# A change to a kernel

A Trainium2 kernel in raw Bass. Each change is traced through the code before it is run; then its result is given, and at the end why.

## The inputs

The reference program's inputs, by name, type and shape:

~~~text
x: float32 [8, 256, 128]
ctx_768: float32 [8, 256, 96]
L0_xattn_W_Q: float32 [128, 128]
L0_xattn_W_K: float32 [96, 128]
L0_xattn_W_V: float32 [96, 128]
L0_xattn_W_O: float32 [128, 128]
L0_xattn_ln_lat_g: float32 [128]
L0_xattn_ln_lat_b: float32 [128]
L0_xattn_ln_in_g: float32 [96]
L0_xattn_ln_in_b: float32 [96]
L0_ffn_W_r: float32 [128, 128]
L0_ffn_W_k: float32 [128, 128]
L0_ffn_W_v: float32 [128, 128]
L0_ffn_mu_r: float32 [128]
L0_ffn_mu_k: float32 [128]
L1_xattn_Wq: float32 [128, 128]
L1_xattn_bq: float32 [128]
L1_xattn_Wk: float32 [96, 128]
L1_xattn_bk: float32 [128]
L1_xattn_Wv: float32 [96, 128]
L1_xattn_bv: float32 [128]
L1_xattn_W1: float32 [128, 256]
L1_xattn_b1: float32 [256]
L1_xattn_W2: float32 [256, 128]
L1_xattn_b2: float32 [128]
L1_ffn_router_w: float32 [8, 128]
L1_ffn_w_gate: float32 [8, 256, 128]
L1_ffn_w_up: float32 [8, 256, 128]
L1_ffn_w_down: float32 [8, 128, 256]
L2_xattn_Wq: float32 [128, 128]
L2_xattn_bq: float32 [128]
L2_xattn_Wk: float32 [96, 128]
L2_xattn_bk: float32 [128]
L2_xattn_Wv: float32 [96, 128]
L2_xattn_bv: float32 [128]
L2_xattn_Wo: float32 [128, 128]
L2_xattn_bo: float32 [128]
L2_ffn_ln_g: float32 [128]
L2_ffn_ln_b: float32 [128]
L2_ffn_rW: float32 [128, 8]
L2_ffn_rb: float32 [8]
L2_ffn_W1: float32 [8, 128, 256]
L2_ffn_b1: float32 [8, 256]
L2_ffn_W2: float32 [8, 256, 128]
L2_ffn_b2: float32 [8, 128]
L3_xattn_ln1_g: float32 [128]
L3_xattn_ln1_b: float32 [128]
L3_xattn_ln2_g: float32 [96]
L3_xattn_ln2_b: float32 [96]
L3_xattn_Wq: float32 [128, 128]
L3_xattn_bq: float32 [128]
L3_xattn_Wk: float32 [96, 128]
L3_xattn_bk: float32 [128]
L3_xattn_Wv: float32 [96, 128]
L3_xattn_bv: float32 [128]
L3_xattn_Wo: float32 [128, 128]
L3_xattn_bo: float32 [128]
L3_ffn_gate_w: float32 [8, 128]
L3_ffn_w1: float32 [8, 128, 128]
L3_ffn_w2: float32 [8, 128, 128]
L3_ffn_w3: float32 [8, 128, 128]
L3_ffn_w1s: float32 [1, 128, 128]
L3_ffn_w2s: float32 [1, 128, 128]
L3_ffn_w3s: float32 [1, 128, 128]
~~~

## The kernel

This version passes the check below. Parts that the changes do not touch are left out, as marked.

~~~python
from contextlib import ExitStack
import concourse.bass as bass
from concourse import mybir
import numpy as np
F32 = mybir.dt.float32
BF16 = mybir.dt.bfloat16
ALU = mybir.AluOpType
ACT = mybir.ActivationFunctionType
AX = mybir.AxisListType.X
P = 128
B = 8
T = 256
D = 128
C = 96
NT = B * T // P
EPS = 1e-5
NBLK = 4
BLK = B * T // NBLK
BT = BLK // P
E = 8
HEADS = {"att0": 8, "att1": 16, "att2": 8}
SLOTS = {
    "att0": [(0, 0), (0, 1), (1, 0), (1, 1), (0, 2), (2, 0)],
    "att1": [(0, 0), (0, 1), (1, 0), (1, 1), (0, 2), (2, 0), (1, 2), (2, 1), (2, 2)],
    "att2": [(0, 0), (0, 1), (1, 0), (1, 1), (0, 2), (2, 0)],
}
TWO_ONES = float(np.array([0x3F803F80], np.uint32).view(np.float32)[0])
MAXROW = 96
PACKS = {
    "consts": [("ident", 128), ("index", 8)],
    "att0": [("wq", 128), ("wk", 128), ("wv", 128), ("xg", 1), ("xb", 1), ("cg", 1), ("cb", 1), ("wo", 128)],
    "ffn0": [("wr", 128), ("wk", 128), ("wv", 128), ("mur", 1), ("muk", 1)],
    "att1": [("wq", 128), ("wk", 128), ("wv", 128), ("bq", 1), ("bk", 1), ("bv", 256),
             ("w1", 256), ("b1", 2), ("w2", 256), ("bo", 128)],
    "moe1": [("router", 8), ("wg", 2048), ("wu", 2048), ("wd", 2048)],
# ... lines 36 to 40 left out
}
STAGES = [s for s in PACKS if s != "consts"]
ATT = ("att0", "att1", "att2")
FLOWS = {"att0": ("att0", "att1"), "att2": ("att2",)}
EARLY = ("att2", 0)
EARLY_BEATS = [(), (), (), (0, 1), (2, 3), (4, 5), (6,), (7,)]
MOE = ("moe1", "moe2", "moe3")
ROW_BEATS = {8: [1, 2, 3, 4, 4, 5, 5, 6], 16: [1 + u for u in range(16)]}
MAX_CHAIN = {8: (0, 2, 2), 16: (0, 3, 3)}
RING = 8
GROUP = 4
STRIP = P // GROUP
REGIONS = 2
COL_BEAT = {8: 3, 16: 6}
GROUP_LAG = 5
VALUE_BEAT = 4
NORM_BEAT = {8: 4, 16: 7}
PLACE_BEAT = {8: 5, 16: 7}
MIX_BEATS = {"stats": (5, 5), "rstd": (6, 6), "norm": (7, 10), "turn": (3, 5), "turned": (4, 6), "rk": (6, 10), "gate": (7, 11),
             "gated": (5, 6), "mixed": (6, 7)}
CHAIN = ("turn", "finish", "turn_o", "ot", "proj", "hid", "proj2", "residual")
CHAIN_BEATS = {8: (1, 2, 4, 5, 6, None, None, 7), 16: (1, 2, 4, 5, 6, 7, 9, 10)}
H = HEADS
PER_BATCH = {s: (1, 8) for s in ATT}
PER_MIX = {"ffn0": (1, 8)}
ALL_ATT = {s: (1, 8) for s in (*ATT, "att3")}
AT_ONCE = ("moe1", "moe2", "att3", "moe3")
GROUPS = (range(0, NT - BT), range(NT - BT, NT))
ROUTE_STEPS = {"moe1": 20, "moe2": 21, "moe3": 17}
NORM_GROUPS = {s: (2, 1) for s in AT_ONCE}
EVENTS = {
    "stats_taken": {**PER_BATCH, **NORM_GROUPS},
    "moments_ready": {**PER_BATCH, **NORM_GROUPS},
    "var_ready": {**PER_BATCH, **NORM_GROUPS},
    "rstd_ready": {**PER_BATCH, **NORM_GROUPS},
    "z_ready": {**PER_BATCH, **{s: (4, 1) for s in AT_ONCE}},
    "zt_psum": {**PER_BATCH, **{s: (4, 1) for s in AT_ONCE}, "att3": (8, 1)},
# ... lines 78 to 87 left out
    "proj_psum": ALL_ATT,
    "xb_ready": {s: (1, 8) for s in ("att1", "att2", "att3")},
    "qk0_ready": PER_BATCH, "qkrest_ready": PER_BATCH, "qk1_ready": PER_BATCH, "qk2_ready": PER_BATCH,
    "rows_psum": {s: (H[s], 8) for s in ATT},
    "max_done": {s: (H[s], 8) for s in ATT},
# ... lines 93 to 95 left out
    "maxt_ready": PER_BATCH,
    "cols_psum": {s: (H[s], 8) for s in ATT},
    "exp_ready": {s: (H[s], 8) for s in ATT},
    "av_done": {s: (H[s] // GROUP, 8) for s in ATT},
    "nd_ready": {s: (REGIONS, 8) for s in ATT},
    "nd_psum": PER_BATCH,
    "den_read": PER_BATCH,
    "hid_psum": {"att1": (1, 8)},
    "hid_ready": {"att1": (1, 8)},
    "mix_stats_taken": PER_MIX,
    "mix_moments_ready": PER_MIX,
# ... lines 107 to 142 left out
class Counts:
    def __init__(self):
        self.base = {}
        for name, stages in EVENTS.items():
            total = 0
            for s in STAGES:
                self.base[name, s] = total
                per, steps = stages.get(s, (0, 0))
                total += per * steps
    def done(self, name, stage, b, k=None):
        if stage == "att1" and isinstance(b, int) and b < 0:
            stage, b = "att0", b + B
        per, steps = EVENTS[name][stage]
        base = self.base[name, stage]
        k = per - 1 if k is None else k
        if isinstance(b, int):
            if b < 0 or (b == 0 and k < 0 and stage != "att1"):
                return base
            if b >= steps:
                return base + per * steps
        return b * per + (base + k + 1)
def build(nc, args, out):
    counts = Counts()
    done = counts.done
    with ExitStack() as ctx:
        def sb(name, shape, dt=F32):
            return ctx.enter_context(nc.sbuf_tensor(name, shape, dt))
        sem = {name: ctx.enter_context(nc.semaphore(name)) for name in EVENTS}
        loaded = {name: ctx.enter_context(nc.semaphore(f"loaded_{name}"))
                  for name in (*PACKS, "x0", "ctx0", "x", "ctx", "ctxt")}
        stack_in = [ctx.enter_context(nc.semaphore(f"stack_in{i}")) for i in range(3)]
        maxrow_in = [ctx.enter_context(nc.semaphore(f"maxrow_in{i}")) for i in range(3)]
        const_ready = ctx.enter_context(nc.semaphore("const_ready"))
        maxrow_ones = ctx.enter_context(nc.semaphore("maxrow_ones"))
        rows_padded = ctx.enter_context(nc.semaphore("rows_padded"))
        values_padded = ctx.enter_context(nc.semaphore("values_padded"))
        wt_out = ctx.enter_context(nc.semaphore("wt_out"))
        scale_in = [ctx.enter_context(nc.semaphore(f"scale_in{i}")) for i in range(2)]
        stored = ctx.enter_context(nc.semaphore("stored"))
        x_sb = sb("x_sb", [P, NT, D])
        ctx_sb = sb("ctx_sb", [P, NT, C])
        ctxt_sb = sb("ctxt_sb", [C, B * T])
        cols = {s: sum(n for _, n in PACKS[s]) for s in PACKS}
        pack = {s: sb(f"pack_{s}", [P, cols[s]]) for s in PACKS if s not in MOE}
        moe_pack = sb("pack_moe", [P, max(cols[s] for s in MOE)])
        for s in MOE:
            pack[s] = moe_pack
        def par(stage, name, rows=P):
            at = 0
            for n, w in PACKS[stage]:
                if n == name:
                    return pack[stage][0:rows, at:at + w]
                at += w
            raise KeyError(name)
# ... lines 197 to 208 left out
        qk_rest = sb("qk_rest", [P, 2, T])
        qk_parts = sb("qk_parts", [P, 6, T], BF16)
        values = {n: sb(f"values{n}", [P, 3, 2, n, STRIP]) for n in (8, 16)}
        stack = [sb(f"stack{i}", [P, 16, 2, T], BF16) for i in range(3)]
        negmax_of = [sb(f"negmax{i}", [P, 2, 16]) for i in range(2)]
        negmax = negmax_of[0]
# ... lines 215 to 230 left out
        ht = sb("ht", [P, 2, 2, BLK])
        late = stack[0][:, :, :, :].rearrange("p h a t -> p (h a t)").bitcast(F32).rearrange("p (n t) -> p n t", t=BLK)
        scale_sb, zs = late[:, 0:2, :], late[:, 2:4, :]
        mix_w = {n: sb(f"mix_w{n}", [P, 2, P]) for n in ("wk", "wr")}
# ... lines 235 to 246 left out
        scratch = nc.dram_tensor("weights_t", (E, B * T), F32, kind="Internal").ap()
        ps = ctx.enter_context(nc.psum_tensor("ps", [P, 8, 512], F32))
        TURN, SIDE = 4, 7
        AV, ND = 5, 6
        def sub_heads(s):
            return H[s] // (GROUP * REGIONS)
        def turned_view(s):
            return ps[:, ND, :].rearrange("p (t h w) -> p t h w", t=2, w=STRIP // sub_heads(s))
        def row_beats(s):
            return ROW_BEATS[H[s]]
        def max_chain(link):
            return lambda s: [row_beats(s)[-1] + MAX_CHAIN[H[s]]["split turn copy".split().index(link)]]
        def head_number(s, a, u):
            return B * sum(H[t] for t in ATT[:ATT.index(s)]) + a * H[s] + u
        def slot(s, a, u):
            return head_number(s, a, u) % RING
        def wait_ring(eng, s, a, u):
            g = head_number(s, a, u) - RING
            if g >= 0:
                eng.wait_ge(sem["av_done"], g // GROUP + 1)
        def buf(s, b):
            return (B * ATT.index(s) + b) % 3
        def batch_at(flow, g):
            stages = FLOWS[flow]
            last = B * len(stages)
            if g < 0:
                return stages[0], g
            return (stages[g // B], g % B) if g < last else (stages[-1], B + g - last)
        def steps_of(flow):
            last = B * len(FLOWS[flow])
            at = lambda g: batch_at(flow, g)
            for g in range(last + 4):
                p, m, a, d, n = (at(g - lag) for lag in (0, 1, 2, 3, -1))
                heads = max([H[s] for s, b in (m, a, d) if valid(b)], default=8)
                yield g - last, heads, p, m, a, d, n
        def heads_at(flow, tail):
            return next((step[1] for step in steps_of(flow) if step[0] == tail), 0)
        def due(flow, step, u, role, beats):
            tail, total = step[0], B * len(FLOWS[flow])
            lag, at = "pmad".index(role), 0
            for back in range(3):
                if back:
                    at += heads_at(flow, tail - back)
                s, b = batch_at(flow, tail + total - lag - back)
                if not valid(b):
                    continue
                for i, k in enumerate(beats(s)):
                    if k == at + u and (back == 0 and k < step[1] or back and at <= k):
                        yield s, b, i
        def group_beats(s):
            return [GROUP * j + COL_BEAT[H[s]] + GROUP_LAG for j in range(H[s] // GROUP)]
        def column_beats(s):
            return [COL_BEAT[H[s]] + u for u in range(H[s])]
        def chain(link):
            def beats(s):
                k = CHAIN_BEATS[H[s]][CHAIN.index(link)]
                return [] if k is None or (s != "att1" and link in ("hid", "proj2")) else [region_beats(s)[-1] + k - H[s]]
            return beats
        def region_beats(s):
            per = H[s] // GROUP // REGIONS
            return [k + 1 for k in group_beats(s)[per - 1::per]]
        def mix_step(flow, g):
            return [b if flow == "att0" and valid(b) else None for b in (g - 4, g - 5, g - 6)]
        def logits_at(s, tiles):
            bank = SIDE if tiles[0] in GROUPS[1] else 1 if s == "moe3" else 5
            return ps[:, bank, tiles[0] * E:(tiles[-1] + 1) * E]
        def turn_bank(s, i):
            return (0, 1, 0, 6)[i] if s in MOE else (6, SIDE, 6, 6)[i]
        def qk_bank(s, p):
            return 6 if s == EARLY[0] and p <= 1 else TURN
        def turn_event(s, i):
            return 4 if s == "att3" and i == 3 else i
        def context_event(i):
            return 4 + i if i else 3
        def wt_bank(s, i):
            return (2, 3, SIDE, SIDE)[i] if s == "moe3" else SIDE
        def mix_at(what, heads):
            return MIX_BEATS[what][heads == 16]
        def batch_before(s, b, back):
            n = B * ATT.index(s) + b - back
            return (ATT[n // B], n % B) if n >= 0 else None
        def valid(b):
            return 0 <= b < B
        def wait(eng, name, stage, b, k=None):
            value = done(name, stage, b, k)
            if isinstance(value, int) and value <= 0:
                return
            eng.wait_ge(sem[name], value)
        def before(stage):
            names = [s for s in STAGES if s != "ffn0"]
            return names[names.index(stage) - 1] if names.index(stage) else None
        def after(stage):
            return STAGES[STAGES.index(stage) + 1]
        def wait_x(eng, stage):
            prev = before(stage)
            if prev:
                eng.wait_ge(sem["x_updated"], done("x_updated", prev, 99))
        def uses(s, b):
            return [st for st in ATT for i in range(B)
                    if buf(st, i) == buf(s, b) and (ATT.index(st), i) <= (ATT.index(s), b)]
        def stack_total(s, b):
            return sum(16 * len(SLOTS[st]) for st in uses(s, b))
        def maxrow_total(s, b):
            return 16 * len(uses(s, b))
        block = ctx.enter_context(nc.Block())
        @block.sync
        def _(sp):
            xin = args["x"].rearrange("(n p) d -> p n d", p=P)
            cin = args["ctx"].rearrange("(n p) d -> p n d", p=P)
            sp.dma_start(x_sb[:, 0:2, :], xin[:, 0:2, :]).then_inc(loaded["x0"], 16)
            sp.dma_start(ctx_sb[:, 0:2, :], cin[:, 0:2, :]).then_inc(loaded["ctx0"], 16)
            for s in ("consts", "att0"):
                sp.dma_start(pack[s][:, :], args[s]).then_inc(loaded[s], 16)
            sp.dma_start(x_sb[:, 2:, :], xin[:, 2:, :]).then_inc(loaded["x"], 16)
            sp.dma_start(ctx_sb[:, 2:, :], cin[:, 2:, :]).then_inc(loaded["ctx"], 16)
            for s in ("ffn0", "att1"):
                sp.dma_start(pack[s][:, :], args[s]).then_inc(loaded[s], 16)
            sp.dma_start(ctxt_sb[:, :], args["ctxt"]).then_inc(loaded["ctxt"], 16)
            for s in ("moe1", "att2", "att3"):
                sp.dma_start(pack[s][:, 0:cols[s]], args[s]).then_inc(loaded[s], 16)
            for flow in FLOWS:
                for g, heads, (s, p), (sm, m), (sa, a), (sd, d), (sn, n) in steps_of(flow):
                    if valid(p):
                        nh, dh, i = H[s], D // H[s], buf(s, p)
                        if s == "att1" and p < 3:
                            sp.wait_ge(rows_padded, p + 1)
                        wait(sp, "cols_psum", s, p - 3)
                        for j, (qa, kc) in enumerate(SLOTS[s]):
                            if j == 0:
                                wait(sp, "qk0_ready", s, p)
                            if j == 1:
                                wait(sp, "qk1_ready", s, p)
                            if j == 4:
                                wait(sp, "qk2_ready", s, p)
                            sp.dma_start(stack[i][j * dh:(j + 1) * dh, 0:nh, :, :],
                                         qk_parts[:, qa:3 + kc + 1:3 + kc - qa, :]).then_inc(stack_in[i], 16)
                    if (s, p) == EARLY:
                        sp.wait_ge(sem["x_updated"], done("x_updated", "moe1", 99))
                        sp.dma_start(pack["moe2"][:, 0:cols["moe2"]], args["moe2"]).then_inc(loaded["moe2"], 16)
                    if valid(m):
                        wait(sp, "maxt_ready", sm, m)
                        wait(sp, "cols_psum", sm, m - 3)
                        i = buf(sm, m)
                        sp.dma_start(stack[i][MAXROW:MAXROW + 3, 0:H[sm], 0, :], maxt[0:3 * H[sm], :])\
                            .then_inc(maxrow_in[i], 16)
            sp.wait_ge(sem["x_updated"], done("x_updated", "moe2", 99))
            sp.dma_start(pack["moe3"][:, 0:cols["moe3"]], args["moe3"]).then_inc(loaded["moe3"], 16)
            def spread(first, last):
                at = slice(first * BLK, (last + 1) * BLK)
                wait(sp, "wt_ready", "moe3", 0, last)
                sp.dma_start(scratch[:, at], wt[:, at]).then_inc(wt_out, 16)
            spread(0, NBLK - 2)
            sp.wait_ge(wt_out, 16)
            def store(blk):
                wait(sp, "x_updated", "moe3", blk)
                sp.dma_start(out.rearrange("(n p) d -> p n d", p=P)[:, blk * BT:(blk + 1) * BT, :],
                             x_sb[:, blk * BT:(blk + 1) * BT, :]).then_inc(stored, 16)
# ... lines 404 to 419 left out
        def _(dve):
# ... lines 421 to 425 left out
            def take_stats(s, n, context):
                if n < 2 and s == "att0":
                    dve.wait_ge(loaded["x" if n else "x0"], 16)
                    dve.wait_ge(loaded["ctx" if n else "ctx0"], 16)
                if n == 0 and s == "att2":
                    wait(dve, "x_updated", before(s), NBLK - 2, E - 1)
                if s == "att1":
                    wait(dve, "mixed", "ffn0", n)
                wait(dve, "rstd_ready", s, n - 1)
# ... lines 435 to 457 left out
            def stats_all(s, g, tiles):
                if tiles[-1] == NT - 1:
                    wait_x(dve, s)
                elif before(s) in MOE:
                    wait(dve, "x_updated", before(s), tiles[-1] // BT, E - 1)
                else:
                    wait(dve, "x_updated", before(s), tiles[-1] // 2)
                wait(dve, "rstd_ready", before(s), 99)
                for t in tiles:
                    last = dve.bn_stats(stats[:, t, :], x_sb[:, t, :])
                last.then_inc(sem["stats_taken"], 1)
                moments_all(s, g, tiles)
            def moments_all(s, g, tiles):
                wait(dve, "stats_taken", s, 0, g)
                for t in tiles:
                    last = dve.bn_aggr(moments[:, t, :], stats[:, t, :])
                last.then_inc(sem["moments_ready"], 1)
            def apply_all(s, g, tiles):
                wait(dve, "moments_ready", s, 0, g)
                wait(dve, "rstd_ready", s, 0, g)
                wait(dve, "zt_psum", before(s), 99)
                for t in tiles:
                    last = dve.tensor_scalar(z[:, t, :], x_sb[:, t, :], moments[:, t, 0:1], rstd[:, 0, t:t + 1],
                                             ALU.subtract, ALU.mult)
                    if t % 4 == 3:
                        last.then_inc(sem["z_ready"], 1)
            def plus_norm(s, g):
                tiles = GROUPS[g]
                wait(dve, "zt_psum", s, 0, tiles[-1] // BT)
                for t in tiles:
                    last = dve.tensor_scalar(z[:, t, :], x_sb[:, t, :], moments[:, t, 0:1], rstd[:, 1, t:t + 1],
                                             ALU.subtract, ALU.mult)
                last.then_inc(sem["x_plus"], 1)
                wait(dve, "x_plus", s, 0, g)
                for t in range(tiles[0], tiles[-1], BT):
                    last = dve.tensor_tensor(x_sb[:, t:t + BT, :], x_sb[:, t:t + BT, :], z[:, t:t + BT, :], ALU.add)
            def finish(s, d):
                nh, dh = H[s], D // H[s]
                wait(dve, "nd_psum", s, d)
                dve.reciprocal(rden[:, :, 0:nh], turned_view(s)[:, :, :, dh]).then_inc(sem["den_read"], 1)
                wait(dve, "den_read", s, d)
                wait(dve, "ot_psum", s, d - 1)
                dve.tensor_tensor(o[:, :, :].rearrange("p t (h c) -> p t h c", h=nh), turned_view(s)[:, :, :, 0:dh],
                                  rden[:, :, 0:nh].unsqueeze(3).to_broadcast([P, 2, nh, dh]), ALU.mult)\
                    .then_inc(sem["o_ready"], 1)
            def residual(s, d):
                bias = s != "att0"
                wait(dve, "proj_psum", s, d)
                if bias:
                    wait(dve, "xb_ready", s, d)
                base = xb[:, :, :] if bias else x_sb[:, 2 * d:2 * d + 2, :]
                dve.tensor_tensor(x_sb[:, 2 * d:2 * d + 2, :],
                                  ps[:, ND, 2 * D:4 * D].rearrange("p (t c) -> p t c", t=2), base, ALU.add)\
                    .then_inc(sem["x_updated"], 1)
            def place_values(s, p):
                nh, dh = H[s], D // H[s]
                wait(dve, "v_psum", s, p)
                wait(dve, "av_done", s, p - 3)
                dve.wait_ge(values_padded, 3)
                vp = ps[:, SIDE, 0:2 * D].rearrange("p (t h c) -> p t h c", t=2, h=nh)
                n, w = sub_heads(s), STRIP // sub_heads(s)
                to = values[nh][:, buf(s, p), :, :, :]
                wide = "p t (r i j) c -> p (t r) i j c"
                if n > 1:
                    bv = par(s, "bv").rearrange("p (t r i j c) -> p (t r) i j c", t=2, r=REGIONS, i=n, j=GROUP)
                    for i in range(n):
                        last = dve.tensor_tensor(to.rearrange(wide, i=n, j=GROUP)[:, :, i, :, i * w:i * w + dh],
                                                 vp.rearrange(wide, i=n, j=GROUP)[:, :, i, :, :], bv[:, :, i, :, :], ALU.add)
                elif s != "att0":
                    bv = par(s, "bv").rearrange("p (h c) -> p h c", h=nh).unsqueeze(1).to_broadcast([P, 2, nh, dh])
                    last = dve.tensor_tensor(to[:, :, :, 0:dh], vp, bv, ALU.add)
                else:
                    last = dve.tensor_copy(to[:, :, :, 0:dh], vp)
                last.then_inc(sem["v_ready"], 1)
            def beat(flow, step, u):
                tail, heads, (s, p), (sm, m), (sa, a), (sd, d), (sn, n) = step
                total, nxt = B * len(FLOWS[flow]), after(FLOWS[flow][-1])
                f, f1, f2 = mix_step(flow, tail + total)
                if u == 0 and valid(n):
                    take_stats(sn, n, sn == "att0")
                if u == mix_at("stats", heads) and f is not None:
                    mix_take_stats(f)
                for st, b, h in due(flow, step, u, "m", row_beats):
                    wait(dve, "rows_psum", st, b, h)
                    if h == 0:
                        before_b = batch_before(st, b, 2)
                        wait(dve, "max_ready", *before_b) if before_b else None
                    dve.tensor_reduce(negmax_of[b % 2][:, :, h:h + 1].rearrange("p t h -> p (t h)"),
                                      ps[:, h % 2, :].rearrange("p (t k) -> p t k", t=2),
                                      AX, ALU.max, negate=True).then_inc(sem["max_done"], 1)
                for st, b, _ in due(flow, step, u, "d", chain("finish")):
                    finish(st, b)
                if valid(p) and u == 1:
                    wait(dve, "qk_ready", s, p)
                    if total + tail > 0 or flow == "att2":
                        prev_s, prev_b = (s, p - 1) if p else (ATT[ATT.index(s) - 1], B - 1)
                        dve.wait_ge(stack_in[buf(prev_s, prev_b)], stack_total(prev_s, prev_b))
                    dve.tensor_copy(qk_parts[:, 0:6:3, :], qk[:, :, :]).then_inc(sem["qk0_ready"], 1)
                if f is not None and u == mix_at("norm", heads):
                    mix_apply_norm(f)
                if valid(p) and u == PLACE_BEAT[heads]:
                    place_values(s, p)
                if f2 is not None and u == mix_at("gated", heads):
                    wait(dve, "val_ready", "ffn0", f2)
                    wait(dve, "mixed", "ffn0", f2 - 1)
                    wait(dve, "gate_ready", "ffn0", f2)
                    dve.scalar_tensor_tensor(out=gv, in0=tanh, scalar=1.0, in1=val, op0=ALU.add, op1=ALU.mult)\
                        .then_inc(sem["gated"], 1)
                for st, b, _ in due(flow, step, u, "d", chain("residual")):
                    residual(st, b)
                if valid(n) and u == NORM_BEAT[heads]:
                    apply_norm(sn, n, sn == "att0")
                if tail == 1 and u == 6:
                    stats_all(nxt, 0, GROUPS[0])
                if tail == 2 and u == 1:
                    apply_all(nxt, 0, GROUPS[0])
            def attention(flow):
# ... lines 575 to 577 left out
                if (first, 0) != EARLY:
                    take_stats(first, 0, first == "att0")
                    apply_norm(first, 0, first == "att0")
                total = B * len(FLOWS[flow])
                for step in steps_of(flow):
                    tail, heads, (s, p), (sm, m), (sa, a), (sd, d), (sn, n) = step
# ... lines 584 to 590 left out
            def mix_take_stats(f):
                s = "ffn0"
                wait(dve, "x_updated", "att0", f)
                wait(dve, "mix_rstd_ready", s, f - 1)
                for t in range(2):
                    last = dve.bn_stats(mix_stats[:, t, :], x_sb[:, 2 * f + t, :])
                last.then_inc(sem["mix_stats_taken"], 1)
                wait(dve, "mix_stats_taken", s, f)
                for t in range(2):
                    last = dve.bn_aggr(mix_moments[:, t, :], mix_stats[:, t, :])
                last.then_inc(sem["mix_moments_ready"], 1)
            def mix_apply_norm(f):
                s = "ffn0"
                wait(dve, "mix_rstd_ready", s, f)
                wait(dve, "mix_moments_ready", s, f)
                wait(dve, "mix_zt_psum", s, f - 1)
                for t in range(2):
                    last = dve.tensor_scalar(z[:, 2 + t, :], x_sb[:, 2 * f + t, :], mix_moments[:, t, 0:1],
                                             mix_rstd[:, t:t + 1], ALU.subtract, ALU.mult)
                last.then_inc(sem["mix_z_ready"], 1)
            def scale_mix_weights():
                dve.wait_ge(loaded["ffn0"], 16)
                for n, mu in (("wk", "muk"), ("wr", "mur")):
                    last = dve.tensor_scalar(mix_w[n][:, 1, :], par("ffn0", n), par("ffn0", mu), None, ALU.mult)
                last.then_inc(sem["mix_scaled"], 1)
                wait(dve, "mix_scaled", "ffn0", 0, 0)
                for n in ("wk", "wr"):
                    last = dve.tensor_tensor(mix_w[n][:, 0, :], par("ffn0", n), mix_w[n][:, 1, :], ALU.subtract)
                last.then_inc(sem["mix_scaled"], 1)
# ... lines 620 to 666 left out
            def router_of(s, g):
                ts = slice(GROUPS[g][0], GROUPS[g][-1] + 1)
                n = len(GROUPS[g])
                def chain(ins):
                    k = steps_taken.get(s, 0)
                    ins.then_inc(sem["route_steps"], 1)
                    wait(dve, "route_steps", s, 0, k)
                    steps_taken[s] = k + 1
                def over(a):
                    return a.unsqueeze(2).to_broadcast([P, n, E])
                return (chain, over, index8.unsqueeze(1).to_broadcast([P, n, E]), lg[:, ts, :],
                        [r[:, ts, :] for r in rt], [r[:, ts] for r in rs], weights[:, ts, :])
            def route_logits(s, g):
                chain, over, idx, lgg, rtg, rsg, wg = router_of(s, g)
                lp = logits_at(s, GROUPS[g]).rearrange("p (n e) -> p n e", e=E)
                wait(dve, "logits_psum", s, 0, g)
                if s == "moe2":
                    rb = par(s, "rb").unsqueeze(1).to_broadcast([P, len(GROUPS[g]), E])
                    chain(dve.tensor_tensor(lgg, lp, rb, ALU.add))
                else:
                    chain(dve.tensor_copy(lgg, lp))
                chain(dve.tensor_reduce(rsg[0], lgg, AX, ALU.max))
                dve.tensor_tensor(rtg[0], lgg, over(rsg[0]), ALU.subtract).then_inc(sem["route_exp_in"], 1)
# ... lines 690 to 720 left out
            def add_bias_of_block(i):
                s = "moe2"
                wait(dve, "bias_psum", s, 0, i)
                wait(dve, "x_updated", s, 0, i + 2)
                xs = x_sb[:, i * BT:(i + 1) * BT, :]
                dve.tensor_tensor(xs, xs, ps[:, 6, :].rearrange("p (t c) -> p t c", t=BT), ALU.add)\
                    .then_inc(sem["bias_added"], 1)
                wait(dve, "bias_added", s, 0, i)
            def beside_first_block(s, e):
                if e == 1:
                    if s == "moe2":
                        plus_norm(s, 1)
                    route_logits(s, 1)
                if e == 3:
                    route_pick(s, 1)
                if e == 4:
                    route_weights(s, 1)
                if s == "moe2" and e >= 4:
                    add_bias_of_block(e - 4)
            def mul_h(s, blk, i):
                wait(dve, "gate_done", s, blk, i)
                wait(dve, "y_psum", s, blk, i - 2)
                dve.tensor_tensor(ht[:, i % 2, 0, :], ps[:, 2 * (i % 2) + 1, :], gated[:, i % 2, :], ALU.mult)\
                    .then_inc(sem["h_ready"], 1)
            def add_y(s, blk, e):
                wait(dve, "y_psum", s, blk, e)
                wait(dve, "x_updated", s, blk, e - 1)
                for t in range(BT):
                    xt = x_sb[:, bass.ds(blk * BT + t, 1), :].rearrange("p a d -> p (a d)")
                    w = weights[:, bass.ds(blk * BT + t, 1), e:e + 1].rearrange("p a d -> p (a d)")
                    last = dve.scalar_tensor_tensor(out=xt, in0=ps[:, 4 + e % 2, t * D:(t + 1) * D],
                                                    scalar=w, in1=xt, op0=ALU.mult, op1=ALU.add)
                last.then_inc(sem["x_updated"], 1)
            def beside_last_block(e):
                first = EARLY[0]
                if e == 0:
                    dve.wait_ge(loaded[first], 16)
                    take_stats(first, 0, False)
                if e == 1:
                    apply_norm(first, 0, False)
                for u in EARLY_BEATS[e]:
                    beat(first, next(steps_of(first)), u)
# ... lines 763 to 832 left out
        def _(pool):
# ... lines 834 to 862 left out
            def add_bias(s, d):
                wait(pool, "mixed", "ffn0", 99) if s == "att1" and d == B - 1 else None
                wait(pool, "x_updated", s, d - 1)
                bo = par(s, "bo").unsqueeze(1).to_broadcast([P, 2, D])
                pool.tensor_tensor(xb[:, :, :], x_sb[:, 2 * d:2 * d + 2, :], bo, ALU.add).then_inc(sem["xb_ready"], 1)
            def split_max(s, m):
                nh = H[s]
                wait(pool, "max_done", s, m)
                wait(pool, "maxt_psum", s, m - 1)
                parts = [negmax_parts[:, :, j * nh:(j + 1) * nh] for j in range(3)]
                whole, rest = negmax_of[m % 2][:, :, 0:nh], negmax_rest[:, :, 0:nh]
                pool.tensor_copy(parts[0], whole).then_inc(sem["max_split"], 1)
                wait(pool, "max_split", s, m, 0)
                pool.tensor_tensor(rest, whole, parts[0], ALU.subtract).then_inc(sem["max_split"], 1)
                wait(pool, "max_split", s, m, 1)
                pool.tensor_copy(parts[1], rest).then_inc(sem["max_split"], 1)
                wait(pool, "max_split", s, m, 2)
                pool.tensor_tensor(parts[2], rest, parts[1], ALU.subtract).then_inc(sem["max_ready"], 1)
            def pad_values():
                for nh in values:
                    to = values[nh][:, :, :, :, :].rearrange("p b t h c -> p (b t) h c")
                    pool.memset(to, 0.0).then_inc(values_padded, 1)
                pool.wait_ge(values_padded, 2)
                for s in ("att0", "att1"):
                    n, dh = sub_heads(s), D // H[s]
                    for i in range(n):
                        for b in range(3):
                            to = values[H[s]][:, b, :, :, :].rearrange("p t (r i j) c -> p (t r) i j c", i=n, j=GROUP)
                            at = i * (STRIP // n) + dh
                            last = pool.memset(to[:, :, i, :, at:at + 1], 1.0)
                last.then_inc(values_padded, 1)
            def attention(flow):
# ... lines 895 to 897 left out
                pad_values() if first == "att0" else None
                total = B * len(FLOWS[flow])
                for tail, heads, (s, p), (sm, m), (sa, a), (sd, d), (sn, n) in steps_of(flow):
                    f, f1, f2 = mix_step(flow, tail + total)
                    if valid(d) and d == 0:
                        pool.wait_ge(loaded[sd], 16)
                    for u in range(heads):
# ... lines 905 to 911 left out
                            wait(pool, "mix_var_ready", "ffn0", f)
                            pool.tensor_tensor(mix_rstd[:, :], mix_var[:, :], neghalf[:, 0, 0:2], ALU.pow)\
                                .then_inc(sem["mix_rstd_ready"], 1)
                        if u == 1 and valid(p):
                            wait(pool, "qk0_ready", s, p)
                            pool.tensor_tensor(qk_rest[:, :, :], qk[:, :, :], qk_parts[:, 0:6:3, :], ALU.subtract)\
                                .then_inc(sem["qkrest_ready"], 1)
                        if u == 2 and valid(p):
                            wait(pool, "qkrest_ready", s, p)
                            pool.tensor_copy(qk_parts[:, 1:6:3, :], qk_rest[:, :, :]).then_inc(sem["qk1_ready"], 1)
                            wait(pool, "qk1_ready", s, p)
                            pool.tensor_tensor(qk_parts[:, 2:6:3, :], qk_rest[:, :, :], qk_parts[:, 1:6:3, :],
                                               ALU.subtract).then_inc(sem["qk2_ready"], 1)
                        if u == 3 and valid(d) and sd != "att0":
                            add_bias(sd, d)
                        if u == 5 and valid(p) and s == "att1" and p < 3:
                            wait(pool, "cols_psum", s, p - 3)
                            pool.memset(stack[buf(s, p)][0:MAXROW, 0:8, 1, :].bitcast(F32), 0.0).then_inc(rows_padded, 1)
                        for st, b, _ in due(flow, (tail, heads), u, "m", max_chain("split")):
                            split_max(st, b)
                        if u == mix_at("mixed", heads) and f2 is not None:
                            wait(pool, "gated", "ffn0", f2)
                            xs = x_sb[:, 2 * f2:2 * f2 + 2, :]
                            pool.tensor_tensor(xs, xs, gv.rearrange("p (t c) -> p t c", t=2), ALU.add)\
                                .then_inc(sem["mixed"], 1)
                    if tail == 1:
                        make_rstd_all(nxt, 0, GROUPS[0])
                    if f1 is not None:
                        wait(pool, "gate_ready", "ffn0", f1)
                        wait(pool, "val_psum", "ffn0", f1 - 1)
                        pool.tensor_tensor(kact, krelu, krelu, ALU.mult).then_inc(sem["kact_ready"], 1)
            for s in STAGES:
                if s in FLOWS:
                    attention(s)
                if s in ("ffn0", *ATT):
                    continue
                pool.wait_ge(loaded[s], 16)
# ... lines 949 to 957 left out
        def _(act):
            act.wait_ge(const_ready, 1)
            def copy_turned(s, p):
                wait(act, "zt_psum", s, p)
                wait(act, "qk_psum", s, p - 1)
                dst = zt[:, 0, 1:1 + T]
                if s == "att0":
                    wait(act, "v_psum", s, p - 1)
                    nc.scalar.activation(dst, ps[:, TURN, 0:T], ACT.Identity, bias=par(s, "xb"), scale=par(s, "xg"))
                    last = nc.scalar.activation(ct[:, 0, :], ps[0:C, TURN, T:2 * T], ACT.Identity, bias=par(s, "cb", C),
                                                scale=par(s, "cg", C))
                else:
                    last = nc.scalar.activation(dst, ps[:, qk_bank(s, p), 0:T], ACT.Copy)
                last.then_inc(sem["zt_ready"], 1)
# ... lines 972 to 984 left out
            def fill_stacks(i):
                rows = stack[i][64:MAXROW, 8:16, :, :].rearrange("p h a t -> p (h a t)").bitcast(F32)
                nc.scalar.activation(rows, zt[64:MAXROW, 0, 0:1].to_broadcast([MAXROW - 64, 8 * T]), ACT.Copy)
                ones = stack[i][MAXROW:MAXROW + 3, :, 1, :].bitcast(F32)
                half = neghalf[MAXROW:MAXROW + 3, 0, 0:1].unsqueeze(2).to_broadcast([3, 16, T // 2])
                nc.scalar.activation(ones, half, ACT.Copy, scale=-2.0 * TWO_ONES).then_inc(maxrow_ones, 1)
            def beat(flow, step, u):
                tail, heads, (s, p), (sm, m), (sa, a), (sd, d), (sn, n) = step
                total, nxt = B * len(FLOWS[flow]), after(FLOWS[flow][-1])
                f, f1, f2 = mix_step(flow, tail + total)
                if tail == 2 and u == 4:
# ... lines 996 to 1014 left out
                for st, b, h in due(flow, step, u, "a", column_beats):
                    i = slot(st, b, h)
                    scale = float(D // H[st]) ** -0.5
                    wait(act, "cols_psum", st, b, h)
                    wait_ring(act, st, b, h)
                    nc.scalar.activation(exps[:, i, :], ps[:, 2 + h % 2, :], ACT.Exp, scale=scale)\
# ... lines 1021 to 1070 left out
            def copy_max(s, m):
                wait(act, "maxt_psum", s, m)
                if (s, m) != ("att0", 0):
                    prev_s, prev_b = (s, m - 1) if m else (ATT[ATT.index(s) - 1], B - 1)
                    act.wait_ge(maxrow_in[buf(prev_s, prev_b)], maxrow_total(prev_s, prev_b))
                rows = 3 * H[s]
                nc.scalar.activation(maxt[0:rows, :], ps[0:rows, SIDE, T:T + T // 2].bitcast(BF16), ACT.Copy)\
                    .then_inc(sem["maxt_ready"], 1)
            def route_exp(s, g):
                ts = slice(GROUPS[g][0], GROUPS[g][-1] + 1)
                wait(act, "route_exp_in", s, 0, g)
                nc.scalar.activation(lg[:, ts, :], rt[0][:, ts, :], ACT.Exp).then_inc(sem["route_exp"], 1)
            def copy_weights(s, i):
                wait(act, "wt_psum", s, 0, i)
                nc.scalar.activation(wt[:, i * BLK:(i + 1) * BLK], ps[0:E, wt_bank(s, i), :], ACT.Copy)\
                    .then_inc(sem["wt_ready"], 1)
# ... lines 1087 to 1142 left out
            def beside_last_block(e):
                first = EARLY[0]
                if e == 2:
                    act.wait_ge(loaded[first], 16)
                    copy_turned(first, 0)
                for u in EARLY_BEATS[e]:
                    beat(first, next(steps_of(first)), u)
                if e == E - 1:
                    copy_turned(first, 1)
# ... lines 1152 to 1195 left out
        def _(pe):
            pe.wait_ge(const_ready, 1)
            def turn(s, p):
                wait(pe, "z_ready", s, p)
                for t in range(2):
                    last = pe.transpose(ps[:, qk_bank(s, p), t * P:(t + 1) * P], z[:, t, :], ident)
                if s == "att0":
                    for t in range(2):
                        last = pe.transpose(ps[0:C, TURN, T + t * P:T + (t + 1) * P], ctx_sb[:, 2 * p + t, :], ident)
                last.then_inc(sem["zt_psum"], 1)
            def turn_all(s, chunks=range(4)):
                for i in chunks:
                    wait(pe, "z_ready", s, 0, i)
                    if i == 2:
                        wait(pe, "zt_ready", s, 0, 0)
                    for t in range(4):
                        last = pe.transpose(ps[:, turn_bank(s, i), t * P:(t + 1) * P], z[:, 4 * i + t, :], ident)
                    last.then_inc(sem["zt_psum"], 1)
            def logits(s, g):
                pe.wait_ge(loaded[s], 16)
                wait(pe, "zt_ready", s, 0, GROUPS[g][-1] // 4)
                for t in GROUPS[g]:
                    last = pe.matmul(logits_at(s, [t]), zt[:, t // 2, 1 + (t % 2) * P:1 + (t % 2 + 1) * P],
                                     par(s, "router"), start=True, stop=True)
                last.then_inc(sem["logits_psum"], 1)
            def turn_weights(s, i):
                wait(pe, "weights_ready", s, 0, 0 if i < NBLK - 1 else 1)
                if i and wt_bank(s, i) == wt_bank(s, i - 1):
                    wait(pe, "wt_ready", s, 0, i - 1)
                for t in range(BT):
                    last = pe.transpose(ps[0:E, wt_bank(s, i), t * P:(t + 1) * P], weights[:, i * BT + t, :], ident)
                last.then_inc(sem["wt_psum"], 1)
            def biases(s, i):
                wait(pe, "wt_ready", s, 0, i)
                wait(pe, "bias_added", s, 0, i - 1) if i else wait(pe, "zt_ready", s, 0)
                for t in range(BT):
                    last = pe.matmul(ps[:, 6, t * D:(t + 1) * D], wt[:, (i * BT + t) * P:(i * BT + t + 1) * P],
                                     par(s, "b2", E), start=True, stop=True)
                last.then_inc(sem["bias_psum"], 1)
# ... lines 1235 to 1250 left out
                    biases(s, e - 4)
                if s == "moe3" and e == 5:
                    turn_weights(s, NBLK - 1)
            def turn_o(s, d, bank):
                wait(pe, "o_ready", s, d)
                for t in range(2):
                    last = pe.transpose(ps[:, bank, t * P:(t + 1) * P], o[:, t, :], ident)
                last.then_inc(sem["ot_psum"], 1)
            def project_o(s, d, bank, at=0):
                wait(pe, "ot_ready", s, d)
                for t in range(2):
                    last = pe.matmul(ps[:, bank, at + t * D:at + (t + 1) * D], ot[:, t * P:(t + 1) * P], par(s, "wo"),
                                     start=True, stop=True)
                last.then_inc(sem["proj_psum"], 1)
            def rows(s, m, h):
                st = stack[buf(s, m)]
                if h == 0:
                    pe.wait_ge(stack_in[buf(s, m)], stack_total(s, m))
                wait(pe, "max_done", s, m, h - 2)
                for t in range(2):
                    last = pe.matmul(ps[:, h % 2, t * T:(t + 1) * T], st[0:MAXROW, h, 0, t * P:(t + 1) * P],
                                     st[0:MAXROW, h, 1, :], start=True, stop=True)
                last.then_inc(sem["rows_psum"], 1)
            def columns(s, a, h):
                st = stack[buf(s, a)]
                if h == 0:
                    pe.wait_ge(maxrow_in[buf(s, a)], maxrow_total(s, a))
                    pe.wait_ge(maxrow_ones, min(a + 1, 3) if s == "att0" else 3)
                wait(pe, "exp_ready", s, a, h - 2)
                for t in range(2):
                    last = pe.matmul(ps[:, 2 + h % 2, t * T:(t + 1) * T], st[0:MAXROW + 3, h, 1, t * P:(t + 1) * P],
                                     st[0:MAXROW + 3, h, 0, :], start=True, stop=True)
                last.then_inc(sem["cols_psum"], 1)
            def averages(s, a, j):
                nh, n = H[s], sub_heads(s)
                r, i = j // n, j % n
                if j == 0:
# ... lines 1288 to 1291 left out
                for kt in range(2):
                    for k in range(GROUP):
                        u = GROUP * j + k
                        last = pe.matmul(ps[STRIP * k:STRIP * (k + 1), AV, r * T:(r + 1) * T],
                                         values[nh][:, buf(s, a), kt, u, :],
                                         exps[:, slot(s, a, u), kt * T:(kt + 1) * T],
                                         start=(i == 0 and kt == 0 and r == 0), stop=(i == n - 1 and kt == 1),
                                         skip_group_check=True)
                last.then_inc(sem["av_done"], 1)
            def turn_max(s, m):
                wait(pe, "max_ready", s, m)
                rows_of = 3 * H[s]
                for t in range(2):
                    last = pe.transpose(ps[0:rows_of, SIDE, T + t * 64:T + (t + 1) * 64].bitcast(BF16),
                                        negmax_parts[:, t, 0:rows_of], ident16[:, :])
                last.then_inc(sem["maxt_psum"], 1)
            def turn_averages(s, d):
                wait(pe, "nd_ready", s, d)
                wait(pe, "x_updated", s, d - 1)
                for t in range(2):
                    for r in range(REGIONS):
                        at = t * 2 * P + r * P
                        last = pe.transpose(ps[:, ND, at:at + P], nd[:, r, t * P:(t + 1) * P], ident)
                last.then_inc(sem["nd_psum"], 1)
            def beat(flow, step, u):
                tail, heads, (s, p), (sm, m), (sa, a), (sd, d), (sn, n) = step
                total, nxt = B * len(FLOWS[flow]), after(FLOWS[flow][-1])
                f, f1, f2 = mix_step(flow, tail + total)
                kv = ct[:, 0, :] if s == "att0" else ctxt_sb[:, p % B * T:(p % B + 1) * T]
# ... lines 1321 to 1324 left out
                if u == 0 and valid(p):
                    wait(pe, "zt_ready", s, p)
                    wait(pe, "hid_ready", sd, d - 1) if sd == "att1" and valid(d - 1) else None
                    pe.matmul(ps[:, qk_bank(s, p), 0:T], par(s, "wq"), zt[:, 0, 1:1 + T], start=True, stop=True)
                    pe.matmul(ps[:, qk_bank(s, p), T:2 * T], par(s, "wk", C), kv, start=True, stop=True)\
# ... lines 1330 to 1423 left out
                def turn_context(i):
                    wait(pe, "zt_ready", s, 0, context_event(i - 1) if i else 1)
                    for t in range(4):
                        last = pe.transpose(ps[0:C, 7, t * P:(t + 1) * P], ctx_sb[:, 4 * i + t, :], ident)
                    last.then_inc(sem["zt_psum"], 1)
# ... lines 1429 to 1495 left out
            def beside_last_block(e):
                first = EARLY[0]
                if e == 2:
                    pe.wait_ge(loaded[first], 16)
                    turn(first, 0)
                for u in EARLY_BEATS[e]:
                    beat(first, next(steps_of(first)), u)
                if e == E - 1:
                    wait(pe, "qk_ready", first, 0)
                    turn(first, 1)
# ... lines 1506 to 1584 left out
def columns(inputs):
    f = {k: np.asarray(a) for k, a in inputs.items()}
    def col(v):
        return v[:, None]
    def row(v):
        return np.broadcast_to(v[None, :], (P, v.shape[0]))
    def heads_last(w, s):
        return w.reshape(w.shape[0], H[s], D // H[s]).transpose(0, 2, 1).reshape(w.shape[0], D)
    def averages_order(s):
        n = H[s] // (GROUP * REGIONS)
        rows = np.arange(D).reshape(REGIONS, n, GROUP, D // H[s])
        return rows.transpose(0, 2, 1, 3).reshape(D)
    def att(s, name, bias=True):
        q, k = f[name + "Wq"], f[name + "Wk"]
        one = {"wq": q, "wk": k, "wv": f[name + "Wv"]}
        if s in H:
            one["wq"], one["wk"] = heads_last(q, s), heads_last(k, s)
        bq, bk = f[name + "bq"], f[name + "bk"]
        if s in H:
            bq, bk = heads_last(bq[None], s)[0], heads_last(bk[None], s)[0]
        one.update(bq=col(bq), bk=col(bk), bv=row(f[name + "bv"]))
        return one
# ... lines 1607 to 1616 left out
    got["att1"] = {**att("att1", n), "bv": np.tile(row(f[n + "bv"]), (1, 2)), "w1": f[n + "W1"][averages_order("att1")], "b1": f[n + "b1"].reshape(2, P).T,
# ... lines 1618 to 1645 left out
def kernel(**inputs):
# ... lines 1647 to 1649 left out
    ctx = np.asarray(inputs["ctx_768"]).reshape(B * T, C)
# ... lines 1651 to 1653 left out
    args = {k[3:]: nc.dram_tensor(k, a.shape, mybir.dt.from_np(a.dtype), kind="ExternalInput").ap()
            for k, a in arrays.items()}
    out = nc.dram_tensor("out", (B * T, D), F32, kind="ExternalOutput").ap()
# ... lines 1657 to 1660 left out
~~~

## The check

Each version is built for the chip and then run in the instruction-level simulator with its race detector on. The run must end, and the outputs must be finite and agree with the reference within bounds. A version can fail by a data race, a semaphore race, a deadlock, NaN or inf, wrong values, a read of memory that it has not written, or a refusal by the build. The simulator fills memory that was never written with NaN and refuses most reads of bytes that still belong to an earlier tile.

## Change 1, to the kernel above

~~~diff
--- before.py
+++ after.py
@@ -56,6 +56,7 @@
 VALUE_BEAT = 4
 NORM_BEAT = {8: 4, 16: 7}
 PLACE_BEAT = {8: 5, 16: 7}
+STACK_BEAT = {8: 3, 16: 6}
 MIX_BEATS = {"stats": (5, 5), "rstd": (6, 6), "norm": (7, 10), "turn": (3, 5), "turned": (4, 6), "rk": (6, 10), "gate": (7, 11),
              "gated": (5, 6), "mixed": (6, 7)}
 CHAIN = ("turn", "finish", "turn_o", "ot", "proj", "hid", "proj2", "residual")
@@ -171,6 +172,7 @@
         loaded = {name: ctx.enter_context(nc.semaphore(f"loaded_{name}"))
                   for name in (*PACKS, "x0", "ctx0", "x", "ctx", "ctxt")}
         stack_in = [ctx.enter_context(nc.semaphore(f"stack_in{i}")) for i in range(3)]
+        stack_rest_in = [ctx.enter_context(nc.semaphore(f"stack_rest_in{i}")) for i in range(3)]
         maxrow_in = [ctx.enter_context(nc.semaphore(f"maxrow_in{i}")) for i in range(3)]
         const_ready = ctx.enter_context(nc.semaphore("const_ready"))
         maxrow_ones = ctx.enter_context(nc.semaphore("maxrow_ones"))
@@ -345,9 +347,15 @@
             return [st for st in ATT for i in range(B)
                     if buf(st, i) == buf(s, b) and (ATT.index(st), i) <= (ATT.index(s), b)]
         def stack_total(s, b):
-            return sum(16 * len(SLOTS[st]) for st in uses(s, b))
+            return sum(16 * 4 for st in uses(s, b))
+        def stack_rest_total(s, b):
+            return sum(16 * (len(SLOTS[st]) - 4) for st in uses(s, b))
         def maxrow_total(s, b):
             return 16 * len(uses(s, b))
+        def stack_slot(eng, s, p, j, landed):
+            (qa, kc), i, n, dh = SLOTS[s][j], buf(s, p), len(SLOTS[s]), D // H[s]
+            eng.dma_start(stack[i][j:j + n * (dh - 1) + 1:n, 0:H[s], :, :],
+                          qk_parts[:, qa:3 + kc + 1:3 + kc - qa, :]).then_inc(landed[i], 16)
         block = ctx.enter_context(nc.Block())
         @block.sync
         def _(sp):
@@ -367,19 +375,14 @@
             for flow in FLOWS:
                 for g, heads, (s, p), (sm, m), (sa, a), (sd, d), (sn, n) in steps_of(flow):
                     if valid(p):
-                        nh, dh, i = H[s], D // H[s], buf(s, p)
                         if s == "att1" and p < 3:
                             sp.wait_ge(rows_padded, p + 1)
                         wait(sp, "cols_psum", s, p - 3)
-                        for j, (qa, kc) in enumerate(SLOTS[s]):
-                            if j == 0:
-                                wait(sp, "qk0_ready", s, p)
-                            if j == 1:
-                                wait(sp, "qk1_ready", s, p)
-                            if j == 4:
-                                wait(sp, "qk2_ready", s, p)
-                            sp.dma_start(stack[i][j * dh:(j + 1) * dh, 0:nh, :, :],
-                                         qk_parts[:, qa:3 + kc + 1:3 + kc - qa, :]).then_inc(stack_in[i], 16)
+                        wait(sp, "qk0_ready", s, p)
+                        stack_slot(sp, s, p, 0, stack_in)
+                        wait(sp, "qk1_ready", s, p)
+                        for j in range(1, 4):
+                            stack_slot(sp, s, p, j, stack_in)
                     if (s, p) == EARLY:
                         sp.wait_ge(sem["x_updated"], done("x_updated", "moe1", 99))
                         sp.dma_start(pack["moe2"][:, 0:cols["moe2"]], args["moe2"]).then_inc(loaded["moe2"], 16)
@@ -552,6 +555,7 @@
                     if total + tail > 0 or flow == "att2":
                         prev_s, prev_b = (s, p - 1) if p else (ATT[ATT.index(s) - 1], B - 1)
                         dve.wait_ge(stack_in[buf(prev_s, prev_b)], stack_total(prev_s, prev_b))
+                        dve.wait_ge(stack_rest_in[buf(prev_s, prev_b)], stack_rest_total(prev_s, prev_b))
                     dve.tensor_copy(qk_parts[:, 0:6:3, :], qk[:, :, :]).then_inc(sem["qk0_ready"], 1)
                 if f is not None and u == mix_at("norm", heads):
                     mix_apply_norm(f)
@@ -927,6 +931,13 @@
                         if u == 5 and valid(p) and s == "att1" and p < 3:
                             wait(pool, "cols_psum", s, p - 3)
                             pool.memset(stack[buf(s, p)][0:MAXROW, 0:8, 1, :].bitcast(F32), 0.0).then_inc(rows_padded, 1)
+                        if u == STACK_BEAT[heads] and valid(p):
+                            wait(pool, "qk2_ready", s, p)
+                            wait(pool, "cols_psum", s, p - 3)
+                            if s == "att1" and p < 3:
+                                pool.wait_ge(rows_padded, p + 1)
+                            for j in range(4, len(SLOTS[s])):
+                                stack_slot(pool, s, p, j, stack_rest_in)
                         for st, b, _ in due(flow, (tail, heads), u, "m", max_chain("split")):
                             split_max(st, b)
                         if u == mix_at("mixed", heads) and f2 is not None:
@@ -1266,6 +1277,7 @@
                 st = stack[buf(s, m)]
                 if h == 0:
                     pe.wait_ge(stack_in[buf(s, m)], stack_total(s, m))
+                    pe.wait_ge(stack_rest_in[buf(s, m)], stack_rest_total(s, m))
                 wait(pe, "max_done", s, m, h - 2)
                 for t in range(2):
                     last = pe.matmul(ps[:, h % 2, t * T:(t + 1) * T], st[0:MAXROW, h, 0, t * P:(t + 1) * P],
~~~

### Trace

1. Hunks in order.
- Constants: new `STACK_BEAT = {8: 3, 16: 6}`.
- Semaphores: three new `stack_rest_in{i}`, one per stack buffer.
- Totals: `stack_total` counts 4 slots per use; `stack_rest_total` counts `len(SLOTS)-4`. New helper `stack_slot` writes partitions `j : j+n*(dh-1)+1 : n` of `stack[i]`.
- SP: issues slots 0 to 3 only, after `qk0_ready` and `qk1_ready`. The `qk2_ready` wait goes.
- DVE: an extra wait on `stack_rest_in` before `qk_parts` is overwritten.
- Pool: at `u == STACK_BEAT[heads]`, waits on `qk2_ready`, `cols_psum`, and for att1 p<3 `rows_padded`, then DMAs for slots 4 and up.
- PE: `rows` waits on `stack_rest_in` at h == 0.

2. Row layout. att0: n=6, dh=16, so slot 5 covers 5, 11, ..., 95 and the slice end is 5+90+1 = 96. All six slots tile 0..95. att1: n=9, dh=8, so slot 8 covers 8, 17, ..., 71 with end 8+63+1 = 72, and nine slots tile 0..71. `rows` and `columns` contract over partitions, with both operands from the same `st` and the same head. Each slot writes query and key parts to the same rows through the `a` dimension, so permuting rows only changes summation order. The source has 128×2×256 elements in (c, h) order and the destination dh×nh×2×256, in the same order. The partition step sits in dim 0, where the Trainium skill's DMA page says the DGE takes the partition. The layout holds.

3. Which parts does each slot need? (0,1) reads indices 0:5:4 = 0,4; (1,0) reads 1:4:2 = 1,3; (1,1) reads 1:5:3 = 1,4. Those need `qk0` and `qk1` only. (0,2) reads 0:6:5 = 0,5; (2,0) reads 2,3; (1,2) reads 1,5; (2,1) reads 2:5:2 = 2,4; (2,2) reads 2,5. All of these need `qk2_ready`, which Pool waits for. Removing the SP wait is sound for slots 0 to 3.

4. Semaphore totals. att0 batch 0: `stack_in[0]` reaches 64, `stack_rest_in[0]` reaches 32. att0 batch 3 (buffer 0 again): 128 and 64. For att1 each use adds 64 and 80. att1 batch 0 has global index 8, buffer 8 % 3 = 2, after att0 batches 2 and 5: rest total 64+80 = 144. Increments match waits. Could one DMA's early completions meet another's wait? Each wait asks for the full running total on a per-buffer semaphore, and DVE waits for the previous batch's full total before the next batch's parts are made. The Trainium skill's DMA page warns about partial counts, but no wait here can be met by a partial total.

5. Reuse of `qk_parts`. At p, u=1, DVE waits for both totals of p-1 and then writes indices 0 and 3. Pool writes 1, 4, 2 and 5 only after `qk0_ready` of that batch. Therefore Pool's queued DMA reads of p-1 are finished. For (att0, 0) no wait is needed. For att2 batch 0 the flow condition makes DVE wait for att1 batch 7. No race appears.

6. Reuse of `stack`. Pool waits on `cols_psum` for p-3, the last reader of that buffer; `wait(..., "att1", p-3)` with p=0 maps to att0 batch 5. Columns for that batch follow its rows reads and its maxrow load. The new DMA destinations are ordered after the old readers.

7. Does Pool progress through att0? At g=0, `heads` is 8 by default. At u=1 Pool makes `qk_rest`; at u=2 it makes `qk1_ready` and `qk2_ready`; at u=3 it waits for its own completed `qk2_ready` and issues slots 4 and 5. At g=4, it waits for columns of batch 1, which belong to the a role at g=3. Those do not require slots 4 and 5 of batch 4. The middle trips run.

8. The handover from att0 to att1. Is Pool's `rows_padded` wait met? For flow att0 `last` is 16. At g=8, `batch_at` gives p = (att1, 0), m = (att0, 7), a = (att0, 6), d = (att0, 5). `heads` is taken by `heads = max([H[s] for s, b in (m, a, d) if valid(b)], default=8)`. p is excluded, so `heads` = 8, although H["att1"] is 16. `STACK_BEAT[8]` is therefore 3.
- At u=3 Pool reaches `pool.wait_ge(rows_padded, p + 1)`, value 1.
- The only printed increment is `pool.memset(stack[buf(s, p)][0:MAXROW, 0:8, 1, :].bitcast(F32), 0.0).then_inc(rows_padded, 1)`, under `u == 5 and valid(p) and s == "att1" and p < 3`. It sits in Pool's own stream, two beats later.

9. Could an earlier increment satisfy it? The guard needs s == att1 and p < 3; the first such step is g=8 itself. Before it, p is att0 in every step, so the semaphore is 0. Pool's stream is in order, so the memset at u=5 cannot be reached past the wait at u=3. The omitted lines of this loop stand before the u=1 branch and are not where this increment is made; the semaphore's value stays 0 by every printed line.

10. Other steps. At g=9, m is (att1, 0), `heads` = 16 and the beat is 6, after the memset at 5, so `rows_padded` 2 would be met. g=10 is similar. Only g=8 has the order reversed. SP also waits at g=8 for `rows_padded` 1 before slot 0 of att1 batch 0, so it stops as well. PE's `rows` of att1 batch 0 would wait for `stack_in[2]`, and Pool no longer reaches `split_max` for the batches in flight, so DVE, ACT and PE run dry.

11. att2 has no `rows_padded` wait. Its Pool DMAs at beat 3 or 6 follow `qk2_ready` from beat 2. This closes, but the run never gets there.

12. Weighing. Layout, totals and overwrite protection hold. The self-wait of Pool at g=8, u=3 is certain on every schedule and no earlier fault was found. The forecast is a hang: Pool waits for a memset that comes later in its own program.

Verdict before the run: it deadlocks (chance of passing: 3 in 100).

### Result

The version deadlocked.

~~~text
DeadlockException: Deadlock detected!
simulate(): machine quiescent with 9 timeline(s) still parked — deadlock:
  Core 0: PL waits for an instruction of its own.
  The program has branches, so an instruction said to be still to come may never run.
  Core 0: PL is stuck at I-3972 (DMACopy, kernel.py:357): rows_padded (Sem198) is 0 and must be >= 1. PL I-3978 (Memset, kernel.py:933) would add 1, but comes 5 instructions after this wait, on the same engine; 2 more instructions would add to it.
  Core 0: SP is stuck at I-137 (EventSemaphore, just before kernel.py:357): rows_padded (Sem198) is 0 and must be >= 1. PL I-3978 (Memset, kernel.py:933) would add 1, but comes 5 instructions after I-3972, where PL is stuck; 2 more instructions would add to it.
  Core 0: PE is stuck at I-7374 (Matmult, kernel.py:1317): max_ready (Sem125) is 7 and must be >= 8. PL I-3992 (TensorTensor, kernel.py:884) would add 1, but comes 13 instructions after I-3972, where PL is stuck; 16 more instructions would add to it.
  Core 0: DVE is stuck at I-866 (EventSemaphore, just before kernel.py:612): mix_rstd_ready (Sem139) is 4 and must be >= 5. PL I-3983 (TensorTensor, kernel.py:917) would add 1, but comes 8 instructions after I-3972, where PL is stuck; 3 more instructions would add to it.
  Core 0: ACT is stuck at I-4867 (EventSemaphore, just before kernel.py:1088): maxt_psum (Sem126) is 7 and must be >= 8. PE I-7375 (Matmult, kernel.py:1317) would add 1, but comes 1 instruction after I-7374, where PE is stuck; 16 more in
~~~

## Trying a fix

Step 8 found this: PL's wait for `rows_padded` (0, must be >= 1) stands at `STACK_BEAT[8]` = 3, while the Memset that would add 1 stands at beat 5, 5 instructions later. Beat 5 suffices, since the memset's branch precedes the DMA branch. SP's wait clears with it.

~~~diff
--- before.py
+++ after.py
@@ -57,5 +57,5 @@
 NORM_BEAT = {8: 4, 16: 7}
 PLACE_BEAT = {8: 5, 16: 7}
-STACK_BEAT = {8: 3, 16: 6}
+STACK_BEAT = {8: 5, 16: 6}
 MIX_BEATS = {"stats": (5, 5), "rstd": (6, 6), "norm": (7, 10), "turn": (3, 5), "turned": (4, 6), "rk": (6, 10), "gate": (7, 11),
              "gated": (5, 6), "mixed": (6, 7)}
~~~

At every step the Pool memset now precedes the wait on `rows_padded`, in beat 5 or before beat 6. The DMAs still start before `split_max` at beat 6, and `cols_psum` of p-3 was already awaited by the memset. No count changes. The remaining risk is a fault that the hang hid in the later batches, such as the interleaved rows of att1 or the left-out lines; the layout, totals and reuse waits appear sound. Chance of passing: 84 in 100.

The patched version passed the check.

The run confirms that placing Pool's wait on `rows_padded` behind its memset cures the deadlock; it was not run on a chip. The wait stays in force. The DMAs of slots 4 and 5 in att0 and att2 never needed beat 5. The forecast's "already awaited by the memset" is true only for att1 with p < 3; in other steps the DMA branch's own `cols_psum` wait does this. Its "before `split_max` at beat 6" holds only for steps of 8 beats: for att1 `max_chain("split")` gives beat 16, so `split_max` runs at beat 0 of the next step, ahead of that step's DMAs at beat 6.

## Why change 1 failed

The deciding rule is in the code and the message: an engine cannot pass a wait whose only increments follow in its own stream. A chip would hang too (not run); each engine has its own instruction stream and program counter, as the Trainium skill's architecture page says.

Before the change SP issued every slot. In the printed lines only SP waited on the padding semaphore, so nothing in Pool's program waited for it ahead of the memset.

The trace in hindsight. The trace's forecast was right, and by the real cause. Steps 8 and 9 decided it.

Step 11 is false in "Pool DMAs at beat 3 or 6". The att2 flow holds only att2 batches and their H is 8, so `heads` is always 8 and the beat in the failing version is always 3.

Step 10 names PE waiting for `stack_in[2]`; PE actually parked earlier, on `max_ready` 7 of 8, which the same step's `split_max` remark explains. That remark does not explain DVE, which parked on `mix_rstd_ready` 4 of 5, a different Pool increment behind the same wait.

Step 9 dismissed left-out lines without seeing them; the message settles this, with `rows_padded` at 0. The patched version's pass supports the layout and totals of steps 2 to 6 in the simulator.

To carry over. When a wait moves onto the only engine that raises its semaphore, check at every step that enough increments stand before it in that engine's program. Where beats place the two, as at a stage handover here, use the `heads` value that the step really computes and not the new stage's own head count.
